# A change to a kernel

A Trainium2 kernel in Tile. Each change is traced through the code before it is run; then its result is given, and at the end why.

## The inputs

The reference program's inputs, by name, type and shape:

~~~text
L0_attn_x: float32 [2, 2048, 256]
L0_attn_Wq: float32 [256, 256]
L0_attn_Wk: float32 [256, 256]
L0_attn_Wv: float32 [256, 512]
L0_attn_Wg: float32 [256, 512]
L0_attn_Wgk1: float32 [256, 16]
L0_attn_Wgk2: float32 [16, 256]
L0_attn_bgk2: float32 [256]
L0_attn_Wo: float32 [512, 256]
L0_attn_g_norm_weight: float32 [128]
L0_ffn_Wr: float32 [256, 8]
L0_ffn_W1: float32 [8, 256, 384]
L0_ffn_W2: float32 [8, 384, 256]
L0_ffn_W3: float32 [8, 256, 384]
L1_attn_ln_gamma: float32 [256]
L1_attn_ln_beta: float32 [256]
L1_attn_W_in: float32 [256, 1024]
L1_attn_conv_w: float32 [512, 1, 4]
L1_attn_conv_b: float32 [512]
L1_attn_A_log: float32 [16]
L1_attn_B_mat: float32 [16, 512]
L1_attn_C_mat: float32 [512, 16]
L1_attn_D_vec: float32 [512]
L1_attn_Wd: float32 [512, 512]
L1_attn_bd: float32 [512]
L1_attn_W_out: float32 [512, 256]
L1_ffn_Wq: float32 [2048, 256]
L1_ffn_keys: float32 [8, 128, 2, 128]
L1_ffn_W_in: float32 [512, 256]
L1_ffn_W_out: float32 [256, 512]
L1_ffn_in_a: float32 [4096, 256]
L1_ffn_in_b: float32 [4096, 512]
L1_ffn_out_a: float32 [4096, 512]
L1_ffn_out_b: float32 [4096, 256]
L2_attn_W_ret: float32 [256, 256]
L2_attn_b_ret: float32 [256]
L2_attn_ln1_scale: float32 [256]
L2_attn_ln1_bias: float32 [256]
L2_attn_W1: float32 [256, 1024]
L2_attn_b1: float32 [1024]
L2_attn_W2: float32 [1024, 256]
L2_attn_b2: float32 [256]
L2_attn_ln2_scale: float32 [256]
L2_attn_ln2_bias: float32 [256]
L2_ffn_k0: bool [512, 1024]
L2_ffn_k1: bool [1024, 1024]
L2_ffn_k2: bool [1024, 256]
L2_ffn_s0: float32 []
L2_ffn_s1: float32 []
L2_ffn_s2: float32 []
L3_attn_q_proj_weight: float32 [256, 256]
L3_attn_k_proj_weight: float32 [256, 256]
L3_attn_v_proj_weight: float32 [256, 256]
L3_attn_o_proj_weight: float32 [256, 256]
L3_ffn_theta: float32 [256, 256]
L3_ffn_phi: float32 [256, 256]
L3_ffn_theta_noise: float32 [256, 256]
L3_ffn_phi_noise: float32 [256, 256]
~~~

## The kernel

This version passes the check below. Parts that the changes do not touch are left out, as marked.

~~~python
from contextlib import ExitStack
import concourse.bass as bass
import concourse.tile as tile
from concourse import mybir
from concourse._compat import with_exitstack
F32 = mybir.dt.float32
U32 = mybir.dt.uint32
U8 = mybir.dt.uint8
BF16 = mybir.dt.bfloat16
AF = mybir.ActivationFunctionType
ALU = mybir.AluOpType
AX = mybir.AxisListType
P = 128
B, S, D = 2, 2048, 256
T = B * S
NT = T // P
EPS = 1e-5
LEVELS = (64, 32, 16, 8, 4, 2, 1)
NEG = -1e30
TINY = 2.0 ** -116
SLOT = 2048
PP = {}
# ... lines 23 to 27 left out
NPP = _at
ROW = {}
# ... lines 30 to 34 left out
NROW = _at
CST = {"ident": 0, "maskq": 128, "maskk": 256, "sel": 384, "one16": 512, "iota8": 513}
NCST = 521
class Ctx:
    pass
def mm(nc, out, pairs):
    n = len(pairs)
    for i, (lhsT, rhs) in enumerate(pairs):
        nc.tensor.matmul(out, lhsT, rhs, start=(i == 0), stop=(i == n - 1))
def norm(g, pool, src, dst, nt):
    nc = g.nc
    st = pool.tile([P, nt, 6], F32, name="ln_st", tag="ln_st")
    mv = pool.tile([P, nt, 2], F32, name="ln_mv", tag="ln_mv")
# ... lines 48 to 50 left out
    rs = pool.tile([P, nt], F32, name="ln_rs", tag="ln_rs")
    nc.scalar.activation(rs, mv[:, :, 1], AF.Sqrt, bias=g.eps)
    nc.vector.reciprocal(rs, rs)
    for i in range(nt):
        nc.vector.tensor_scalar(dst[:, i, :], src[:, i, :], mv[:, i, 0:1], rs[:, i : i + 1],
                                ALU.subtract, ALU.mult)
def turn(g, src, dst, nt, scale=None, bias=None):
    nc = g.nc
    for c in range(2):
        ps = g.psum()
        for i in range(nt):
            nc.tensor.transpose(ps[:, i * P : (i + 1) * P], src[:, i, c * P : (c + 1) * P], g.ident)
        if scale is not None:
            nc.vector.tensor_scalar(dst[:, c, :], ps[:, : nt * P], scale[:, c : c + 1],
                                    bias[:, c : c + 1], ALU.mult, ALU.add)
# ... lines 66 to 69 left out
def wload(g, name, cols, src):
    t = g.w.tile([P, SLOT], F32, name=name, tag="w")
    g.nc.sync.dma_start(t[:, :cols], src)
    return t
def layer0_attn(g, tc, a):
    nc = g.nc
    TB = 256
    nch = TB // P
    with ExitStack() as es:
        wp = es.enter_context(tc.tile_pool(name="gla1", bufs=1))
        wk = es.enter_context(tc.tile_pool(name="gla2", bufs=2))
# ... lines 81 to 84 left out
        gk1 = wp.tile([P, 2, 16], F32, name="gk1")
        nc.sync.dma_start(gk1, a["l0_gk1"])
        gk2 = wp.tile([17, 256], F32, name="gk2")
        nc.sync.dma_start(gk2, a["l0_gk2"])
        lm = wp.tile([P, 7 * 64 + P], U8, name="lm")
        nc.sync.dma_start(lm, a["cst8"])
        cm = wp.tile([P, 2 * TB], F32, name="cm")
# ... lines 92 to 95 left out
        for i in range(2):
            t = wp.tile([P, 2, 2 * nch, P], F32, name=f"AT{i}")
            nc.gpsimd.memset(t, 0.0)
            ATs.append(t)
        for b in range(B):
            St = wk.tile([P, 2, P], F32, name="St", tag="St", bufs=4)
            nc.vector.memset(St, 0.0)
            for blk in range(S // TB):
                tok = b * S + blk * TB
                ti = tok // P
                AT = ATs[blk % 2]
# ... lines 107 to 109 left out
                qT = wk.tile([P, 2, TB], F32, name="qT", tag="qT")
                kT = wk.tile([P, 2, TB], F32, name="kT", tag="kT")
# ... lines 112 to 120 left out
                v = wp.tile([P, nch, 512], F32, name="v", tag="v", bufs=1)
                sg = wp.tile([P, nch, 512], F32, name="sg", tag="sg", bufs=1)
# ... lines 123 to 133 left out
                z1 = wk.tile([17, TB], F32, name="z1", tag="z1")
# ... lines 135 to 139 left out
                la = wk.tile([P, 2 * TB], F32, name="la", tag="la", bufs=1)
                nc.scalar.activation(la, pz, AF.Abs)
                nc.scalar.activation(la, la, AF.Exp, scale=-1.0)
                lr = wk.tile([P, 2 * TB], F32, name="lr", tag="E")
# ... lines 144 to 148 left out
                G = wk.tile([P, 2 * TB], F32, name="G", tag="G")
                nc.vector.tensor_tensor_scan(G, cm, la, 0.0, ALU.mult, ALU.add)
                eG = wk.tile([P, 2, TB], F32, name="eG", tag="eG")
                nc.scalar.activation(eG.rearrange("p c n -> p (c n)"), G, AF.Exp, scale=1.0 / 16)
                qh = wk.tile([P, 2, TB], F32, name="qh", tag="qh")
                nc.vector.tensor_tensor(qh, qT, eG, ALU.mult)
                kh = wk.tile([P, 2, TB], F32, name="kh", tag="kh", bufs=1)
# ... lines 156 to 165 left out
                ks = wk.tile([P, 2, nch, P], F32, name="ks", tag="ks", bufs=1)
# ... lines 167 to 177 left out
                for i in range(nch):
                    Sn = wk.tile([P, 2, P], F32, name="St", tag="St", bufs=4)
# ... lines 180 to 186 left out
                for li, m in enumerate(LEVELS):
# ... lines 188 to 190 left out
                    E = wk.tile([P, 2 * TB], F32, name="E", tag="E")
# ... lines 192 to 195 left out
                    qt = wk.tile([P, TB], F32, name="qt", tag="qt")
# ... lines 197 to 224 left out
                o = wk.tile([P, nch, 4, P], F32, name="o", tag="o", bufs=1)
                for i in range(nch):
                    for r in range(2):
                        ps = g.psum()
                        for c in range(2):
                            h = 2 * c + r
                            nc.tensor.matmul(ps[:, c * P : (c + 1) * P], AT[:, r, c * nch + i, :],
                                             v[:, i, h * P : (h + 1) * P], start=True, stop=False)
                            nc.tensor.matmul(ps[:, c * P : (c + 1) * P],
                                             qh[r * 64 : (r + 1) * 64, c, i * P : (i + 1) * P],
                                             states[i][r * 64 : (r + 1) * 64, c, :], start=False, stop=True)
                        nc.scalar.copy(o[:, i].rearrange("p (c r) d -> p c r d", r=2)[:, :, r, :],
                                       ps[:, : 2 * P].rearrange("p (c d) -> p c d", c=2))
                o3 = o.rearrange("p i h d -> p (i h) d")
                sq = wk.tile([P, 4 * nch, P], F32, name="sq", tag="sq", bufs=1)
                nc.gpsimd.tensor_tensor(sq, o3, o3, ALU.mult)
                rr = wk.tile([P, 4 * nch], F32, name="rr", tag="rr")
# ... lines 242 to 247 left out
                for i in range(nch):
# ... lines 249 to 251 left out
                    oT = wk.tile([P, 4, P], F32, name="oT", tag="oT")
# ... lines 253 to 256 left out
def first_norm(g, pool, ti):
    xn = pool.tile([P, 4, D], F32, name="xn0", tag="xn0", bufs=1)
    norm(g, pool, g.x[:, ti : ti + 4, :], xn, 4)
    turn(g, xn, g.xT[:, :, ti * P : (ti + 4) * P], 4)
def layer0_moe(g, tc, a):
    nc = g.nc
    TB = 512
    NB = T // TB
    with ExitStack() as es:
        wp = es.enter_context(tc.tile_pool(name="moe1", bufs=1))
        wk = es.enter_context(tc.tile_pool(name="moe2", bufs=2))
        wr = wp.tile([P, 2, 8], F32, name="wr")
        nc.sync.dma_start(wr, a["l0_wr"])
        top = wp.tile([P, NT, 8], F32, name="top")
        idx = wp.tile([P, NT, 8], U32, name="idx")
# ... lines 272 to 279 left out
        e = wp.tile([P, NT], F32, name="e")
        nc.vector.tensor_tensor(e, top[:, :, 1], top[:, :, 0], ALU.subtract)
        nc.scalar.activation(e, e, AF.Exp)
        w1 = wp.tile([P, NT], F32, name="w1")
        nc.vector.tensor_scalar(w1, e, 1.0, None, ALU.add)
        nc.vector.reciprocal(w1, w1)
        nc.vector.tensor_tensor(e, e, w1, ALU.mult)
        fi = wp.tile([P, NT, 2], F32, name="fi")
        nc.vector.tensor_copy(fi, idx[:, :, 0:2])
        iota = g.cst[:, CST["iota8"] : CST["iota8"] + 8].unsqueeze(1).to_broadcast([P, NT, 8])
        comb = wp.tile([P, NT, 8], F32, name="comb")
        c2 = wp.tile([P, NT, 8], F32, name="c2")
# ... lines 292 to 295 left out
        for ex in range(8):
            w13 = wload(g, f"w13_{ex}", 1536, a["l0_w13"][ex])[:, :1536].rearrange("p (k n) -> p k n", k=2)
            w2 = wload(g, f"w2_{ex}", 768, a["l0_w2"][ex])[:, :768].rearrange("p (k n) -> p k n", k=3)
            for n in range(NB):
                xt = g.xT[:, :, n * TB : (n + 1) * TB]
                act = wk.tile([P, 3, TB], F32, name="act", tag="act")
# ... lines 302 to 319 left out
def layer1(g, tc, a):
    nc = g.nc
    TB = 256
    nt = TB // P
    with ExitStack() as es:
        wp = es.enter_context(tc.tile_pool(name="l1a", bufs=1))
        wk = es.enter_context(tc.tile_pool(name="l1b", bufs=1))
        bt = wp.tile([P, 4, 16], F32, name="bt")
        nc.sync.dma_start(bt, a["l1_bt"])
        ct = wp.tile([16, 512], F32, name="ct")
        nc.sync.dma_start(ct, a["l1_ct"])
        na = wp.tile([16, 1], F32, name="na")
        nc.sync.dma_start(na, a["l1_alog"])
        nc.scalar.activation(na, na, AF.Exp)
        nc.vector.tensor_scalar(na, na, -1.0, None, ALU.mult)
        inv = wp.tile([P, 16], F32, name="inv")
        nc.vector.memset(inv, 1.0 / 512)
# ... lines 337 to 345 left out
        def pcol(name, i=0):
            return pp[:, PP[name] + i : PP[name] + i + 1]
        for b in range(B):
            prev_xr = prev_hs = None
            for blk in range(S // TB):
                tok = b * S + blk * TB
# ... lines 352 to 354 left out
                xn = wk.tile([P, nt, D], F32, name="xn1", tag="xn1", bufs=2)
                norm(g, wk, xb, xn, nt)
                turn(g, xn, xt, nt)
                hn = wk.tile([P, nt, D], F32, name="hn", tag="hn")
                norm(g, wk, xn, hn, nt)
                hT = wk.tile([P, 2, TB], F32, name="hT", tag="hT")
                turn(g, hn, hT, nt, pp[:, PP["gamma"] : PP["gamma"] + 2], pp[:, PP["beta"] : PP["beta"] + 2])
                xr = wk.tile([P, 4, TB + 3], F32, name="xr", tag="xr", bufs=2)
                if prev_xr is None:
                    nc.gpsimd.memset(xr[:, :, 0:3], 0.0)
                else:
                    nc.gpsimd.tensor_copy(xr[:, :, 0:3], prev_xr[:, :, TB : TB + 3])
                prev_xr = xr
                sgt = wk.tile([P, 4, TB], F32, name="sgt", tag="sgt")
# ... lines 369 to 379 left out
                xs = wk.tile([P, 4, TB], F32, name="xs", tag="xs")
# ... lines 381 to 388 left out
                sp = wk.tile([P, 4, TB], F32, name="sp", tag="sp")
                la = wk.tile([P, 4, TB], F32, name="la1", tag="la1")
# ... lines 391 to 402 left out
                lb = wk.tile([P, 4, TB], F32, name="lb", tag="lb")
# ... lines 404 to 411 left out
                dl = wk.tile([16, TB], F32, name="dl", tag="dl")
                nc.scalar.copy(dl, pd[0:16, 0:TB])
                dA = wk.tile([16, TB], F32, name="dA", tag="dA")
                nc.scalar.activation(dA, pd[0:16, 0:TB], AF.Exp, scale=na)
                nc.vector.tensor_tensor(dl, dl, pb[0:16, 0:TB], ALU.mult)
                hs = wk.tile([16, TB], F32, name="hs", tag="hs", bufs=2)
                nc.vector.tensor_tensor_scan(hs, dA, dl, 0.0 if prev_hs is None else prev_hs[:, TB - 1 : TB],
                                             ALU.mult, ALU.add)
                prev_hs = hs
# ... lines 421 to 436 left out
def layer1_ffn(g, a, wk, xn, xt, xb, wq, keys, fwi, fwo, nt, TB):
    nc = g.nc
    mx = wk.tile([P, 16, nt, 8], F32, name="mx", tag="mx")
    ix = wk.tile([P, 16, nt, 8], U32, name="ix", tag="ix")
    for m2 in range(8):
# ... lines 442 to 446 left out
        qm = wk.tile([P, 2, TB], F32, name="qm", tag="qm", bufs=2)
# ... lines 448 to 456 left out
    gate = wk.tile([P, 8, nt], F32, name="gate", tag="gate")
    nc.vector.tensor_tensor(gate, mx[:, 0:8, :, 0], mx[:, 8:16, :, 0], ALU.add)
    nc.vector.tensor_scalar(gate, gate, 0.0, None, ALU.max)
    fx = wk.tile([P, 16, nt], F32, name="fx", tag="fx")
    nc.vector.tensor_copy(fx, ix[:, :, :, 0])
    nc.vector.scalar_tensor_tensor(fx[:, 0:8, :], fx[:, 0:8, :], 128.0, fx[:, 8:16, :], ALU.mult, ALU.add)
    ind = wk.tile([P, 8, nt], U32, name="ind", tag="ind", bufs=2)
    nc.vector.tensor_scalar(ind, fx[:, 0:8, :], 4095.0, None, ALU.min)
    for j in range(nt):
        tt = slice(j * P, (j + 1) * P)
        hid = g.psum()
        mm(nc, hid, [(xt[:, k, tt], fwi[:, k, :]) for k in range(2)])
        hs = wk.tile([P, 512], F32, name="hid", tag="hid", bufs=2)
        lin = wk.tile([P, 8], F32, name="lin", tag="lin", bufs=2)
        scr = wk.tile([P, 512], F32, name="scr", tag="scr")
        for h in range(8):
            G = wk.tile([P, 768], F32, name="G1", tag="G1", bufs=5)
            nc.gpsimd.indirect_dma_start(G, None, a["tab_in"], bass.IndirectOffsetOnAxis(ap=ind[:, h, j : j + 1], axis=0))
            nc.vector.tensor_tensor_reduce(scr[:, 0:D], xn[:, j, :], G[:, 0:D], gate[:, h, j : j + 1], 0.0,
                                           ALU.mult, ALU.add, lin[:, h : h + 1])
# ... lines 477 to 482 left out
        hT = wk.tile([P, 4, P], F32, name="hgT", tag="hgT")
# ... lines 484 to 487 left out
        lout = wk.tile([P, 8], F32, name="lout", tag="lout", bufs=2)
        for h in range(8):
            G = wk.tile([P, 768], F32, name="G1", tag="G1", bufs=5)
            nc.gpsimd.indirect_dma_start(G, None, a["tab_out"], bass.IndirectOffsetOnAxis(ap=ind[:, h, j : j + 1], axis=0))
            nc.vector.tensor_tensor_reduce(scr, hs, G[:, 0:512], gate[:, h, j : j + 1], 0.0,
                                           ALU.mult, ALU.add, lout[:, h : h + 1])
            nc.vector.scalar_tensor_tensor(xb[:, j, :], G[:, 512:768], lout[:, h : h + 1], xb[:, j, :],
                                           ALU.mult, ALU.add)
def layer2_attn(g, tc, a):
    nc = g.nc
    TB = 512
    nt = 4
    def row(name):
        return g.rows[:, ROW[name] : ROW[name] + D].unsqueeze(1).to_broadcast([P, nt, D])
    def pcol(name, i):
        return g.pp[:, PP[name] + i : PP[name] + i + 1]
    with ExitStack() as es:
        wk = es.enter_context(tc.tile_pool(name="l2a", bufs=1))
        wr = wload(g, "l2_wr", 512, a["l2_wr"])[:, :512].rearrange("p (k n) -> p k n", k=2)
        w1 = wload(g, "l2_w1", 2048, a["l2_w1"]).rearrange("p (k n) -> p k n", k=2)
        w2 = wload(g, "l2_w2", 2048, a["l2_w2"]).rearrange("p (k n) -> p k n", k=8)
        half = wk.tile([P, TB], F32, name="half")
        nc.vector.memset(half, 0.5)
        for b in range(B):
            prev = None
            for blk in range(S // TB):
                tok = b * S + blk * TB
                ti = tok // P
                xb = g.x[:, ti : ti + nt, :]
                xt = g.xT[:, :, tok : tok + TB]
                xn = wk.tile([P, nt, D], F32, name="xn2", tag="xn2")
                norm(g, wk, xb, xn, nt)
                turn(g, xn, xt, nt)
                ret = wk.tile([P, 2, TB], F32, name="ret", tag="ret", bufs=2)
                for c in range(2):
                    ps = g.psum()
                    mm(nc, ps, [(wr[:, k, c * P : (c + 1) * P], xt[:, k, :]) for k in range(2)])
                    sig = wk.tile([P, TB], F32, name="sig", tag="sig")
                    nc.scalar.activation(sig, ps, AF.Sigmoid, bias=pcol("b_ret", c))
                    nc.vector.tensor_tensor_scan(ret[:, c, :], sig, half,
                                                 0.0 if prev is None else prev[:, c, TB - 1 : TB],
                                                 ALU.add, ALU.mult)
                prev = ret
                for i2 in range(2):
                    ps = g.psum()
                    for i in range(2):
                        for c in range(2):
                            ii = 2 * i2 + i
                            nc.tensor.transpose(ps[:, i * D + c * P : i * D + (c + 1) * P],
                                                ret[:, c, ii * P : (ii + 1) * P], g.ident)
                    xv = xn[:, 2 * i2 : 2 * i2 + 2, :].rearrange("p i d -> p (i d)")
                    nc.vector.tensor_tensor(xv, xv, ps, ALU.add)
                h = wk.tile([P, nt, D], F32, name="h2", tag="h2")
                norm(g, wk, xn, h, nt)
                nc.gpsimd.tensor_tensor(h, h, row("ln1s"), ALU.mult)
                nc.gpsimd.tensor_tensor(h, h, row("ln1b"), ALU.add)
                hT = wk.tile([P, 2, TB], F32, name="hT2", tag="hT2")
                turn(g, h, hT, nt)
                f = wk.tile([P, 8, TB], F32, name="f2", tag="f2")
                for m in range(8):
                    ps = g.psum()
                    mm(nc, ps, [(w1[:, k, m * P : (m + 1) * P], hT[:, k, :]) for k in range(2)])
                    nc.scalar.activation(f[:, m, :], ps, AF.Gelu_apprx_tanh, bias=pcol("b1", m))
                nc.gpsimd.tensor_tensor(h, h, row("b2"), ALU.add)
                for i2 in range(2):
                    ps = g.psum()
                    for i in range(2):
                        ii = 2 * i2 + i
                        mm(nc, ps[:, i * D : (i + 1) * D],
                           [(f[:, m, ii * P : (ii + 1) * P], w2[:, m, :]) for m in range(8)])
                    hv = h[:, 2 * i2 : 2 * i2 + 2, :].rearrange("p i d -> p (i d)")
                    nc.vector.tensor_tensor(hv, hv, ps, ALU.add)
                norm(g, wk, h, xn, nt)
                nc.gpsimd.tensor_tensor(xn, xn, row("ln2s"), ALU.mult)
                nc.gpsimd.tensor_tensor(xb, xb, row("ln2b"), ALU.add)
                nc.gpsimd.tensor_tensor(xb, xb, xn, ALU.add)
def layer2_ffn(g, tc, a):
    nc = g.nc
    TB = 512
    with ExitStack() as es:
        wk = es.enter_context(tc.tile_pool(name="l2b", bufs=1))
        w0 = g.w.tile([P, SLOT], F32, name="l2_k0w", tag="w")
        kb = wk.tile([P, 2, 2048], U8, name="kb", tag="kb", bufs=2)
        nc.sync.dma_start(kb, a["l2_k0"])
        nc.vector.tensor_tensor(w0, kb[:, 0, :], kb[:, 1, :], ALU.subtract)
        nc.vector.tensor_scalar(w0, w0, 2.0, None, ALU.mult)
        w0 = w0.rearrange("p (k n) -> p k n", k=2)
        wsl = []
        for q in range(5):
            t = g.w.tile([P, SLOT], F32, name=f"l2_k{q}w", tag="w")
            kc = wk.tile([P, 2, 2048], U8, name="kb", tag="kb", bufs=2)
            nc.sync.dma_start(kc[:, 0, :], a["l2_k12"][q])
            nc.vector.tensor_scalar(t, kc[:, 0, :], 2.0, -1.0, ALU.mult, ALU.add)
            wsl.append(t)
        w1 = [wsl[k // 2][:, (k % 2) * 1024 : (k % 2 + 1) * 1024] for k in range(8)]
        w2 = wsl[4].rearrange("p (k n) -> p k n", k=8)
        s0 = ROW["s"]
        s2x = wk.tile([P, 2], F32, name="s2x")
        nc.vector.tensor_scalar(s2x, g.rows[:, s0 : s0 + 2], 2.0, None, ALU.mult)
        for n in range(T // TB):
            xt = g.xT[:, :, n * TB : (n + 1) * TB]
            h1 = wk.tile([P, 8, TB], F32, name="h1", tag="h1")
            for m in range(8):
                ps = g.psum()
                mm(nc, ps, [(w0[:, k, m * P : (m + 1) * P], xt[:, k, :]) for k in range(2)])
                if m % 2:
                    nc.vector.tensor_scalar(h1[:, m, :], ps, s2x[:, 0:1], 0.0, ALU.mult, ALU.max)
                else:
                    nc.scalar.activation(h1[:, m, :], ps, AF.Relu, scale=s2x[:, 0:1])
            h2 = wk.tile([P, 8, TB], F32, name="h2b", tag="h2b")
            for m in range(8):
                ps = g.psum()
                mm(nc, ps, [(w1[k][:, m * P : (m + 1) * P], h1[:, k, :]) for k in range(8)])
                if m % 2:
                    nc.vector.tensor_scalar(h2[:, m, :], ps, s2x[:, 1:2], 0.0, ALU.mult, ALU.max)
                else:
                    nc.scalar.activation(h2[:, m, :], ps, AF.Relu, scale=s2x[:, 1:2])
            for i2 in range(2):
                ps = g.psum()
                for i in range(2):
                    ii = 2 * i2 + i
                    mm(nc, ps[:, i * D : (i + 1) * D],
                       [(h2[:, m, ii * P : (ii + 1) * P], w2[:, m, :]) for m in range(8)])
                t0 = 4 * n + 2 * i2
                xv = g.x[:, t0 : t0 + 2, :].rearrange("p i d -> p (i d)")
                nc.vector.scalar_tensor_tensor(xv, ps, g.rows[:, s0 + 2 : s0 + 3], xv, ALU.mult, ALU.add)
def polar_weights(g, pool, a, cs):
    nc = g.nc
    th = pool.tile([P, 4, 512], F32, name="th")
    nc.sync.dma_start(th, a["l3_th"])
    an = pool.tile([P, 2, 512], F32, name="an")
    n = pool.tile([P, 2, 512], F32, name="an_n")
    nc.vector.tensor_tensor(an[:, 0, :], th[:, 0, :], th[:, 1, :], ALU.add)
    nc.vector.tensor_tensor(an[:, 1, :], th[:, 2, :], th[:, 3, :], ALU.add)
    nc.vector.tensor_scalar(n[:, 0, :], an[:, 0, :], 0.15915494309189535, 0.25, ALU.mult, ALU.add)
    nc.vector.tensor_scalar(n[:, 1, :], an[:, 1, :], 0.15915494309189535, None, ALU.mult)
    nc.vector.tensor_scalar(n, n, 12582912.0, None, ALU.add)
    nc.vector.tensor_scalar(n, n, 12582912.0, None, ALU.subtract)
    for c in (6.28125, 0.0019350051879882812, 3.019916050561733e-07):
        nc.vector.scalar_tensor_tensor(an, n, -c, an, ALU.mult, ALU.add)
    nc.vector.tensor_scalar(an[:, 0, :], an[:, 0, :], 1.5707963267948966, None, ALU.add)
    nc.vector.tensor_scalar(an, an, 3.1415925, -3.1415925, ALU.min, ALU.max)
    for w in range(2):
        nc.scalar.activation(cs[:, :, w * D : (w + 1) * D], an[:, w, :].rearrange("p (k n) -> p k n", k=2), AF.Sin)
def layer3_ffn(g, tc, a):
    nc = g.nc
    with ExitStack() as es:
        wk = es.enter_context(tc.tile_pool(name="l3f", bufs=2))
        cs = wk.tile([P, 2, 512], F32, name="cs", bufs=1)
        with tc.tile_pool(name="l3p", bufs=1) as pw:
            polar_weights(g, pw, a, cs)
        for n in range(NT // 4):
            xb = g.x[:, 4 * n : 4 * n + 4, :]
            xn = wk.tile([P, 4, D], F32, name="xn3", tag="xn3")
            norm(g, wk, xb, xn, 4)
            turn(g, xn, g.xT[:, :, n * 512 : (n + 1) * 512], 4)
            r = wk.tile([P, 4, D], F32, name="r3", tag="r3")
            for i in range(4):
                t = 4 * n + i
                ps = g.psum()
                mm(nc, ps, [(g.xT[:, k, t * P : (t + 1) * P], cs[:, k, :]) for k in range(2)])
                sq = wk.tile([P, 2, D], F32, name="sq3", tag="sq3")
                nc.scalar.activation(sq.rearrange("p w d -> p (w d)"), ps, AF.Square)
                nc.vector.scalar_tensor_tensor(r[:, i, :], sq[:, 0, :], TINY, sq[:, 1, :], ALU.max, ALU.add)
            nc.scalar.activation(r, r, AF.Sqrt)
            nc.gpsimd.tensor_tensor(xb, xb, r, ALU.add)
def layer3_attn(g, tc, a, out):
    nc = g.nc
    NQ = S // P
    with ExitStack() as es:
        wk = es.enter_context(tc.tile_pool(name="l3a", bufs=2))
        pst = es.enter_context(tc.tile_pool(name="l3s", bufs=3, space=bass.MemoryType.PSUM))
        psa = es.enter_context(tc.tile_pool(name="l3v", bufs=2, space=bass.MemoryType.PSUM))
        wqk = g.w3a.rearrange("p (k n) -> p k n", k=2)
        wv = g.w3b[:, 0:1024].rearrange("p (k n) -> p k n", k=2)
        wo = g.w3b[:, 1024:2048].rearrange("p (h n) -> p h n", h=4)
        sel = g.cst[:, CST["sel"] : CST["sel"] + P]
        one16 = g.cst[:, CST["one16"] : CST["one16"] + 1]
        idb = wk.tile([P, P], BF16, name="idb", bufs=1)
        nc.vector.tensor_copy(idb, g.ident)
        mkb = wk.tile([P, P], BF16, name="mkb", bufs=1)
        nc.vector.tensor_copy(mkb, g.cst[:, CST["maskq"] : CST["maskq"] + P])
        vvs, mns = [], []
        for i in range(2):
            vv = wk.tile([P, NQ, P], F32, name=f"vv3_{i}", bufs=1)
            nc.gpsimd.memset(vv, 0.0)
            nc.gpsimd.memset(vv.rearrange("p t (j e) -> p t j e", e=32)[:, :, :, 16:17], 1.0)
            vvs.append(vv)
            mn = wk.tile([P, 4, P], F32, name=f"mn{i}", bufs=1)
            nc.gpsimd.memset(mn, 0.0)
            mns.append(mn)
        def s_tile():
            return pst.tile([P, 2, 512], F32, name="ps_s", tag="s")
        def v_tile():
            return psa.tile([P, 512], F32, name="ps_v", tag="v")
        def row(j):
            return slice(32 * j, 32 * j + 32)
        class Group:
            pass
        def project(n8):
            G = Group()
            G.b, G.hg = n8 // 4, n8 % 4
            G.qT = wk.tile([P, S], F32, name="qT3", tag="qT3")
            G.kT = wk.tile([P, S], F32, name="kT3", tag="kT3")
            G.vv = vvs[n8 % 2]
            pieces = []
            def qk(n, w, k, st):
                def go():
                    dst = G.kT if w else G.qT
                    if k == 0:
                        st["ps"] = v_tile()
                    c = w * 512 + G.hg * P
                    nc.tensor.matmul(st["ps"], wqk[:, k, c : c + P],
                                     g.xT[:, k, G.b * S + n * 512 : G.b * S + (n + 1) * 512],
                                     start=(k == 0), stop=(k == 1))
                    if k == 1:
                        nc.scalar.activation(dst[:, n * 512 : (n + 1) * 512], st["ps"], AF.Identity,
                                             bias=one16 if w else 0.0)
                return go
            def val(n, i, st):
                def go():
                    if i == 0:
                        st["ps"] = v_tile()
                    t0 = G.b * S + (4 * n + i) * P
                    mm(nc, st["ps"][:, i * P : (i + 1) * P],
                       [(g.xT[:, k, t0 : t0 + P], wv[:, k, G.hg * P : (G.hg + 1) * P]) for k in range(2)])
                    if i == 3:
                        nc.scalar.copy(
                            G.vv[:, 4 * n : 4 * n + 4, :].rearrange("p t (j e) -> p (t j) e", e=32)[:, :, 0:16],
                            st["ps"].rearrange("p (u e) -> p u e", e=32)[:, :, 0:16])
                return go
            for n in range(4):
                for w in range(2):
                    st = {}
                    pieces += [qk(n, w, 0, st), qk(n, w, 1, st)]
            for n in range(4):
                st = {}
                pieces += [val(n, i, st) for i in range(4)]
            return G, pieces
        def greatest(G, fill):
            mp = wk.tile([P, NQ, 4, 4], F32, name="mp", tag="mp")
            nc.gpsimd.memset(mp, -NEG)
            late = []
            for qi in range(NQ):
                nk = (qi + 1) * P
                for ch in range((nk + 511) // 512):
                    k0 = ch * 512
                    w = min(512, nk - k0)
                    last = k0 + w == nk
                    two = [s_tile(), s_tile()]
                    for j in range(4):
                        nc.tensor.matmul(two[j // 2][:, j % 2, 0:w], G.qT[row(j), qi * P : (qi + 1) * P],
                                         G.kT[row(j), k0 : k0 + w], start=True, stop=not last)
                    if last:
                        for j in range(4):
                            nc.tensor.matmul(two[j // 2][:, j % 2, w - P : w], idb, mkb, start=False, stop=True)
                    for jp in range(2):
                        nc.vector.tensor_reduce(mp[:, qi, 2 * jp : 2 * jp + 2, ch], two[jp][:, :, 0:w],
                                                AX.X, ALU.max, negate=True)
                    if late:
                        late.pop(0)()
                    if fill:
                        fill.pop(0)()
                if qi % 4 == 3:
                    late += fold(G, mp, qi // 4)
            for f in late + fill:
                f()
            fill.clear()
        def fold(G, mp, n):
            mn = mns[n % 2]
            st = {}
            def one():
                nc.vector.tensor_reduce(mn.rearrange("p t (j e) -> p t j e", e=32)[:, :, :, 16],
                                        mp[:, 4 * n : 4 * n + 4], AX.X, ALU.min)
            def two():
                st["ps"] = v_tile()
                for i in range(4):
                    nc.tensor.transpose(st["ps"][:, i * P : (i + 1) * P], mn[:, i, :], g.ident)
            def three():
                qv = G.qT[:, n * 512 : (n + 1) * 512]
                nc.vector.tensor_tensor(qv, qv, st["ps"], ALU.add)
            return [one, two, three]
        def weigh(G, av, pts, kt, c0, first, last):
            for j in range(4):
                nc.tensor.matmul(av[row(j), c0:512], G.vv[:, kt, row(j)], pts[j // 2][:, j % 2, c0:512],
                                 start=first, stop=last)
        def divide(G, qb, av, out_pieces, direct):
            sv = wk.tile([P, 512], F32, name="sv", tag="sv", bufs=5)
            nc.vector.tensor_copy(sv, av)
            st = {}
            def sums():
                st["ps"] = v_tile()
                mm(nc, st["ps"], [(sel, sv)])
                rv = wk.tile([P, 512], F32, name="rv", tag="rv")
                nc.vector.reciprocal(rv, st["ps"])
                nc.vector.tensor_tensor(sv, sv, rv, ALU.mult)
            t0 = G.b * NQ + 4 * qb
            def prod(i2):
                def go():
                    ps = v_tile()
                    for i in range(2):
                        ii = 2 * i2 + i
                        mm(nc, ps[:, i * D : (i + 1) * D], [(sv[:, ii * P : (ii + 1) * P], wo[:, G.hg, :])])
                    xv = g.x[:, t0 + 2 * i2 : t0 + 2 * i2 + 2, :].rearrange("p i d -> p (i d)")
                    if direct:
                        nc.vector.tensor_tensor(xv, xv, ps, ALU.add)
                    else:
                        yo = wk.tile([P, 512], F32, name="yo", tag="yo")
                        nc.scalar.copy(yo, ps)
                        nc.gpsimd.tensor_tensor(xv, xv, yo, ALU.add)
                    if G.hg == 3 and i2 == 1:
                        nc.sync.dma_start(out[:, t0 : t0 + 4, :], g.x[:, t0 : t0 + 4, :])
                return go
            out_pieces += [prod(0), prod(1)]
            return sums
        def exponentials(G, direct):
            outs = []
            units = [(qb, kt, n == 0, n == 4 * qb + 3)
                     for qb in range(4)
                     for n, kt in enumerate(list(range(4 * qb, 4 * qb + 4)) + list(range(4 * qb)))]
            held, late, av = None, [], None
            for qb, kt, first, last in units:
                c0 = max(0, kt - 4 * qb) * P
                two = [s_tile(), s_tile()]
                for j in range(4):
                    nc.tensor.matmul(two[j // 2][:, j % 2, c0:512], G.kT[row(j), kt * P : (kt + 1) * P],
                                     G.qT[row(j), qb * 512 + c0 : (qb + 1) * 512], start=True, stop=True)
                pts = []
                for jp in range(2):
                    pt = wk.tile([P, 2, 512], F32, name="pt", tag="pt", bufs=6)
                    nc.scalar.activation(pt[:, :, c0:512], two[jp][:, :, c0:512], AF.Exp, scale=0.25)
                    if kt >= 4 * qb:
                        nc.gpsimd.affine_select(pt[:, :, c0 : c0 + P], pt[:, :, c0 : c0 + P],
                                                pattern=[[0, 2], [1, P]], compare_op=ALU.is_ge, fill=0.0,
                                                base=0, channel_multiplier=-1)
                    pts.append(pt)
                if held:
                    held()
                if late:
                    late.pop(0)()
                def held(qb=qb, pts=pts, kt=kt, c0=c0, first=first, last=last):
                    nonlocal av
                    if first:
                        av = v_tile()
                    weigh(G, av, pts, kt, c0, first, last)
                    if last:
                        late.append(divide(G, qb, av, outs, direct))
                if first and direct and qb:
                    late += outs
                    outs.clear()
            held()
            return late, outs
        with tc.manual_schedule():
            G, pieces = project(0)
            for f in pieces:
                f()
            fill = []
            for n8 in range(8):
                nxt = None
                if n8 < 7:
                    nxt, pieces = project(n8 + 1)
                    fill = fill + pieces
                greatest(G, fill)
                late, outs = exponentials(G, n8 == 7)
                fill = late + outs
                G = nxt
            for f in fill:
                f()
@with_exitstack
def four_layers(ctx: ExitStack, tc: tile.TileContext, a, out):
    nc = tc.nc
    g = Ctx()
    g.nc = nc
    keep = ctx.enter_context(tc.tile_pool(name="keep", bufs=1))
    g.cst = keep.tile([P, NCST], F32, name="cst")
    nc.sync.dma_start(g.cst, a["cst"])
    g.ident = g.cst[:, 0:P]
    g.x = keep.tile([P, NT, D], F32, name="x")
    g.xT = keep.tile([P, 2, T], F32, name="xT")
    xin = a["x"].rearrange("b (n p) d -> p (b n) d", p=P)
    for n in range(8):
        nc.scalar.dma_start(g.x[:, 4 * n : 4 * n + 4, :], xin[:, 4 * n : 4 * n + 4, :])
    g.rows = keep.tile([P, NROW], F32, name="rows")
    nc.scalar.dma_start(g.rows, a["rows"].to_broadcast([P, NROW]))
    g.pp = keep.tile([P, NPP], F32, name="pp")
    nc.scalar.dma_start(g.pp, a["pp"])
    g.eps = keep.tile([P, 1], F32, name="eps")
    nc.vector.memset(g.eps, EPS)
    g.one = keep.tile([P, 1], F32, name="one")
    nc.vector.memset(g.one, 1.0)
    with tc.tile_pool(name="pm", bufs=8, space=bass.MemoryType.PSUM) as pm:
        g.psum = lambda: pm.tile([P, 512], F32, name="ps_m", tag="m")
        with tc.tile_pool(name="w", bufs=7) as g.w:
            layer0_attn(g, tc, a)
            layer0_moe(g, tc, a)
            layer1(g, tc, a)
            layer2_attn(g, tc, a)
            layer2_ffn(g, tc, a)
        w3 = ctx.enter_context(tc.tile_pool(name="w3", bufs=1))
        g.w3a = w3.tile([P, 2048], F32, name="w3a")
        nc.sync.dma_start(g.w3a, a["l3_wqk"])
        g.w3b = w3.tile([P, 2048], F32, name="w3b")
        nc.sync.dma_start(g.w3b, a["l3_wvo"])
        layer3_ffn(g, tc, a)
    layer3_attn(g, tc, a, out.rearrange("b (n p) d -> p (b n) d", p=P))
def _layout(v):
    import numpy as np
    def km(w):
        k, n = w.shape
        return np.ascontiguousarray(w.reshape(k // P, P, n).transpose(1, 0, 2).reshape(P, -1))
    def cat(*ws):
        return np.concatenate(ws, axis=1)
    def pc(x):
        return x.reshape(-1, P).T
    def heads(w):
        o = np.zeros((w.shape[0], 16, 32), w.dtype)
        o[:, :, :16] = w.reshape(w.shape[0], 16, 16)
        return o.reshape(w.shape[0], 512)
    f = np.float32
    i = np.arange(P)
    cst = np.zeros((P, NCST), f)
    cst[:, 0:128] = np.eye(P, dtype=f)
    cst[:, 128:256] = np.where(i[None, :] > i[:, None], f(NEG), f(0))
    cst[:, 256:384] = np.where(i[:, None] > i[None, :], f(NEG), f(0))
    cst[:, 384:512] = i[:, None] == 32 * (i[None, :] // 32) + 16
    cst[:, 512] = i % 32 == 16
    cst[:, 513:521] = np.arange(8)
    cst8 = np.zeros((P, 7 * 64 + P), bool)
    for n, m in enumerate(LEVELS):
        c = np.arange(64)
        cst8[:, n * 64 : (n + 1) * 64] = (i[:, None] // (2 * m) == c[None, :] // m) & (i[:, None] % (2 * m) < m)
    cst8[:, 7 * 64 :] = np.eye(P, dtype=bool)
    d = {"x": v["L0_attn_x"], "cst": cst, "cst8": cst8}
    d["l0_wA"] = km(cat(v["L0_attn_Wq"], v["L0_attn_Wk"], v["L0_attn_Wv"]))
    d["l0_wB"] = cat(km(v["L0_attn_Wg"]), km(v["L0_attn_Wo"]))
    d["l0_gk1"] = km(v["L0_attn_Wgk1"]).reshape(P, 2, 16)
    d["l0_gk2"] = np.concatenate([v["L0_attn_Wgk2"], v["L0_attn_bgk2"][None]], axis=0)
    d["l0_wr"] = km(v["L0_ffn_Wr"]).reshape(P, 2, 8)
    d["l0_w13"] = np.stack([km(cat(v["L0_ffn_W1"][e], v["L0_ffn_W3"][e])) for e in range(8)])
    d["l0_w2"] = np.stack([km(v["L0_ffn_W2"][e]) for e in range(8)])
    d["l1_wi"] = km(v["L1_attn_W_in"])
    d["l1_wd"] = km(v["L1_attn_Wd"])
    d["l1_wc"] = cat(km(v["L1_attn_W_out"]), km(v["L1_ffn_W_in"].T))
    d["l1_bt"] = km(v["L1_attn_B_mat"].T).reshape(P, 4, 16)
    d["l1_ct"] = v["L1_attn_C_mat"].T
    d["l1_alog"] = v["L1_attn_A_log"].reshape(16, 1)
    wq = v["L1_ffn_Wq"].T
    d["l1_wq"] = np.stack([km(wq[:, :1024]), km(wq[:, 1024:])])
    d["l1_keys"] = v["L1_ffn_keys"].transpose(3, 2, 0, 1).reshape(P, -1)
    d["l1_fwo"] = km(v["L1_ffn_W_out"].T)
    d["tab_in"] = cat(v["L1_ffn_in_a"], v["L1_ffn_in_b"])
    d["tab_out"] = cat(v["L1_ffn_out_a"], v["L1_ffn_out_b"])
    d["l2_wr"] = km(v["L2_attn_W_ret"])
    d["l2_w1"] = km(v["L2_attn_W1"])
    d["l2_w2"] = km(v["L2_attn_W2"])
    k0, k1, k2 = (v[f"L2_ffn_k{n}"] for n in range(3))
    d["l2_k0"] = np.stack([km(k0[:256]), km(k0[256:])], axis=1)
    d["l2_k12"] = np.stack([km(k1[256 * q : 256 * (q + 1)]) for q in range(4)] + [km(k2)])
    d["l3_wqk"] = km(cat(heads(v["L3_attn_q_proj_weight"].T), heads(v["L3_attn_k_proj_weight"].T)))
    d["l3_wvo"] = cat(km(heads(v["L3_attn_v_proj_weight"].T)), km(heads(v["L3_attn_o_proj_weight"]).T))
    d["l3_th"] = np.stack([km(v["L3_ffn_" + n]) for n in ("theta", "theta_noise", "phi", "phi_noise")], axis=1)
    d["pp"] = cat(pc(v["L1_attn_ln_gamma"]), pc(v["L1_attn_ln_beta"]),
                  v["L1_attn_conv_w"].reshape(4, P, 4).transpose(1, 0, 2).reshape(P, 16),
                  pc(v["L1_attn_conv_b"]), pc(v["L1_attn_D_vec"]), pc(v["L1_attn_bd"]),
                  pc(v["L2_attn_b_ret"]), pc(v["L2_attn_b1"]))
    d["rows"] = np.concatenate(
        [v["L0_attn_g_norm_weight"], v["L2_attn_ln1_scale"], v["L2_attn_ln1_bias"], v["L2_attn_b2"],
         v["L2_attn_ln2_scale"], v["L2_attn_ln2_bias"]]
        + [np.reshape(v[f"L2_ffn_s{n}"], (1,)) for n in range(3)])[None]
    return {n: np.ascontiguousarray(x) for n, x in d.items()}
def _build(arrays):
    import concourse.bacc as bacc
    nc = bacc.Bacc("TRN2", target_bir_lowering=False, num_devices=1)
    a = {n: nc.dram_tensor(f"in_{n}", x.shape, mybir.dt.from_np(x.dtype), kind="ExternalInput").ap()
         for n, x in arrays.items()}
    out = nc.dram_tensor("out_0", (B, S, D), F32, kind="ExternalOutput").ap()
    with tile.TileContext(nc) as tc:
        four_layers(tc, a, out)
    return nc
def kernel(**inputs):
    import numpy as np
    from concourse.bass_utils import run_bass_kernel_spmd
    arrays = _layout({n: np.asarray(x) for n, x in inputs.items()})
    nc = _build(arrays)
    r = run_bass_kernel_spmd(nc, [{f"in_{n}": x for n, x in arrays.items()}], core_ids=[0])
    return r.results[0]["out_0"]
~~~

## The check

Each version is built for the chip and then run in the instruction-level simulator with its race detector on. The run must end, and the outputs must be finite and agree with the reference within bounds. A version can fail by a data race, a semaphore race, a deadlock, NaN or inf, wrong values, a read of memory that it has not written, or a refusal by the build. The simulator fills memory that was never written with NaN and refuses most reads of bytes that still belong to an earlier tile. Tile gives a tile its slot at its first write; tiles of one tag take their slots in the order in which the code first writes them, while other ready work may be reordered; a deadlock over slots is found when the kernel is built.

## Change 1, to the kernel above

~~~diff
--- before.py
+++ after.py
@@ -750,9 +750,7 @@
                         fill.pop(0)()
                 if qi % 4 == 3:
                     late += fold(G, mp, qi // 4)
-            for f in late + fill:
-                f()
-            fill.clear()
+            return late + fill
         def fold(G, mp, n):
             mn = mns[n % 2]
             st = {}
@@ -800,12 +798,12 @@
                 return go
             out_pieces += [prod(0), prod(1)]
             return sums
-        def exponentials(G, direct):
+        def exponentials(G, late, direct):
             outs = []
             units = [(qb, kt, n == 0, n == 4 * qb + 3)
                      for qb in range(4)
                      for n, kt in enumerate(list(range(4 * qb, 4 * qb + 4)) + list(range(4 * qb)))]
-            held, late, av = None, [], None
+            held = av = None
             for qb, kt, first, last in units:
                 c0 = max(0, kt - 4 * qb) * P
                 two = [s_tile(), s_tile()]
@@ -847,8 +845,8 @@
                 if n8 < 7:
                     nxt, pieces = project(n8 + 1)
                     fill = fill + pieces
-                greatest(G, fill)
-                late, outs = exponentials(G, n8 == 7)
+                late = greatest(G, fill)
+                late, outs = exponentials(G, late, n8 == 7)
                 fill = late + outs
                 G = nxt
             for f in fill:
~~~

### Trace

1. The diff, in order.
 - `greatest`: the drain `for f in late + fill: f()` and `fill.clear()` go; the closures not yet run are returned. They touch `mn`, PSUM tag "v" (`psa`, bufs=2), `G.qT`, and the next group's `qT`/`kT`/`vv`.
 - `exponentials` gains the parameter `late`, and `held = av = None` no longer resets it.
 - The caller passes the list on. No new tile, shape or semaphore.

2. Trips in `greatest`. Chunks per `qi` are 1 for 0..3, 2 for 4..7, 3 for 8..11 and 4 for 12..15, so 4+8+12+16 = 40 trips. Each trip pops at most one `late` and one `fill`. Folds are appended after trips 4, 12, 24 and 40. The first three folds run in trips 5-7, 13-15 and 25-27. Fold 3 is always returned whole: `one, two, three`.

3. Do scores read `qT` before its fold? Fold 3 adds to columns 1536:2048. They are first read at `qb` = 3, after 4+8+12 = 24 units. With one pop per unit, `one, two, three` run in units 0, 1 and 2. Folds 0 to 2 ran inside `greatest`. The `G.qT` order holds.

4. Length of `fill`. `project` gives 4·2·2 = 16 `qk` pieces and 4·4 = 16 `val` pieces, 32 in all. For n8=0, `fill` is 32 long and empties in 40 trips. `exponentials` then starts with three closures. At its end the last `held()` appends the `sums` of qb 3, and `outs` holds 8 `prod`s, none having been moved because `direct` is false. It returns 1+8 = 9.

5. For n8=1, `fill` = 9+32 = 41. Indices are `sums` 0, `prod` 1-8, `qk` 9-24, `val` 25-40. Forty trips run indices 0..39. Index 37, `val(3,0)`, runs in trip 38 and allocates a "v" tile, X. `val(3,1)` and `val(3,2)` write it in trips 39 and 40. `val(3,3)`, with the last matmuls and the `nc.scalar.copy` that reads X, remains. The returned list is `[one, two, three, val(3,3)]`.

6. Does the next group's data arrive in time? `val(3,3)` would run in unit 3 of this `exponentials`, before the next group's `weigh`. Its values would be right, if its turn comes.

7. "v" slots for n8=1, two in total.
 - Entering `exponentials`: X is open in one slot. The tile of `val(2,*)` was finished by its copy, so the other slot is free.
 - Unit 0: `held` is None; `one` runs on VectorE, with no PSUM.
 - Unit 1: `held()` for unit 0 comes before the pop. `if first: av = v_tile()`, and `weigh` writes it, taking the free slot. X and `av` now hold both.
 - Unit 1, then `late.pop(0)()` is `two`: `st["ps"] = v_tile()` and four transposes into a third tile, Z.

8. Can X or `av` be released before Z's first write? X needs the matmuls and copy of `val(3,3)`, popped in unit 3. `av` needs the weighs of units 1..3 and `nc.vector.tensor_copy(sv, av)`, which `held` reaches in the loop trip of unit 4. Both come after `two` in the code, and both need TensorE matmuls behind `two`'s transposes. The Trainium skill's "TensorE: Matmul & The Clock Gate" says that MATMULs start and complete in program order and that only LDWEIGHTS is pulled ahead, so the queue keeps the order in which the build puts them.

9. Could the builder move `val(3,3)` ahead? It does not depend on Z, so a free scheduler might. This code is traced under `with tc.manual_schedule():`, which by its name keeps the written order. In that order the wait is a cycle: Z waits for X's release, X's release waits for `val(3,3)`, which stands behind Z on TensorE.

10. Why the removed drain did not meet this: after trip 40 it ran `one, two, three, val(3,3)` with X and Z as the only open tiles, and `av` came afterwards. For n8=0 nothing of `val` remains, so in unit 1 only `av` and Z are open, which fits; `three` frees Z in unit 2. Thus n8=0 goes through.

11. Remaining places. For n8=2..6 the count is 41 again and the state recurs. For n8=7 `fill` is 9 long and drains, leaving three fold closures. `sums` for qb 0 is appended in the trip of unit 4 and popped there, after `av` has been copied. Tag "s" has 3 slots and its order is unchanged. No bytes are added, and no operand is new to its engine.

12. Weighing. Data order and values would hold; the one fault is in tag "v" at n8=1, unit 1: three tiles open at once for two slots, with both releases behind the waiting write. The build's slot allocation should meet it first, before any value is computed. The remaining doubt is whether the scheduler reorders under `manual_schedule`. The forecast is a deadlock over slots.

Verdict before the run: it deadlocks (chance of passing: 7 in 100).

### Result

The version deadlocked.

~~~text
DeadlockException: Deadlock detected!
Tile ps_v_21842 (needed by I-21843, InstMatmult from kernel.py::763) is waiting for a slot of tag 'v' of pool 'l3v' (bufs=2); all of that tag's slots are held by ps_v_21785, ps_v_21837.
If the tiles on a line above must be live at the same time, raise bufs= for their tag or give some of them another tag.
  line 969, in kernel: nc = _build(arrays)
  line 962, in _build: with tile.TileContext(nc) as tc:
~~~

## Trying a fix

Steps 7 and 8 found it at n8=1: ps_v_21785 is X, ps_v_21837 is `av`, and ps_v_21842 is Z of `two`, refused by tag 'v' at bufs=2. The order in `return late + fill` is the fault: the remaining `val` must come before `two`.

~~~diff
--- before.py
+++ after.py
@@ -751,5 +751,5 @@
                 if qi % 4 == 3:
                     late += fold(G, mp, qi // 4)
-            return late + fill
+            return fill + late
         def fold(G, mp, n):
             mn = mns[n % 2]
~~~

For n8=1..6 `val(3,3)` now runs in unit 0 and closes X before `av` opens in unit 1. Then `one`, `two`, `three` run in units 1 to 3, with only `av` and Z open, and `sums` follows in unit 4. Fold 3 still precedes unit 24, its first reader. No space is added. The remaining risk is a second ordering fault or a race that the deadlock hid; it looks small. Chance of passing: 91 in 100.

The patched version passed the check.

The patch cures the fault: with `fill + late` the build orders every instruction and the values pass; it was not run on a chip. The run does not show the unit in which each closure runs. Little is given up: for n8=1..6 `val(3,3)` moves forward to unit 0 and each closure of fold 3 comes one unit later. The leftovers of both lists still carry over into `exponentials`, as the change intended.

## Why change 1 failed

The deciding rule is given by the check and the message together: a tile gets its slot at its first write, and where all slots of its tag are held, that write waits. If every release stands behind the waiting write in the kept order, nothing can proceed. Before the change, `for f in late + fill: f()` closed the half-written tile before `av` took a slot.

On a chip. The build stops while the instructions are being ordered, so no program exists and nothing reaches a chip.

The trace in hindsight. The forecast was right. Steps 5, 7 and 8 decided it, and their counts hold when taken again from the code.

Step 9 rested on a guess, that `manual_schedule()` "by its name keeps the written order"; the result bears it out at this place, since nothing moved `val(3,3)` ahead. The recurrence for n8=2..6 in step 11 was not reached by the failing version, as the build stopped first. The patched version passes through those groups with the reordered list.

Step 1 lists too much: by the count of step 5 the only closure of `fill` that is ever returned is `val(3,3)`, which touches the next group's `vv` but not its `qT` or `kT`.

To carry over. When a drain between two phases is removed and closures carry over under a manual schedule, count closures against trips to find a tile left open. Then count the open tiles of its tag, that one included, at each first write of a further tile before the closure that frees it. If that write finds every slot held, it deadlocks where every release stands behind it in the kept order.
